# Early gather of the second batch tile into a borrowed buffer, with the first ids loaded by the sync engine and the first tile peeled from the tensor engine's loop

A Trainium2 kernel in raw Bass, reviewed for correctness before it was run.

## The reference

~~~python
import numpy as np
import jax
import jax.numpy as jnp
def _softmax(x, axis=-1):
    return jax.nn.softmax(x, axis=axis)
def _gelu(x):
    return jax.nn.gelu(x, approximate=True)
def _silu(x):
    return jax.nn.silu(x)
def _sigmoid(x):
    return jax.nn.sigmoid(x)
def _layernorm(x, axis=-1, eps=1e-05):
    m = jnp.mean(x, axis=axis, keepdims=True)
    v = jnp.var(x, axis=axis, keepdims=True)
    return (x - m) / jnp.sqrt(v + eps)
def _scatter_add(tgt, idx, src, axis=0):
    return tgt.at[idx].add(src)
def _segment_sum(src, seg, n):
    return jax.ops.segment_sum(src, seg, n)
kernel_name = 'mk_dlrm_tower_d1_rec_r8_456d15'
def setup_inputs(seed: int=0):
    np.random.seed(seed)
    _w = jnp.asarray
    def _rec_inputs():
        import jax
        import jax.numpy as jnp
        _tk = jax.random.key(seed)
        dense_ctx = jax.random.normal(jax.random.fold_in(_tk, 190), (2048, 16), jnp.float32)
        ids = jnp.stack([jax.random.randint(jax.random.fold_in(_tk, 200 + f), (2048,), 0, v, jnp.int32) for f, v in enumerate([1000, 1000, 12500, 1000, 12500, 1250, 1000, 12500, 1000, 125000, 125000, 12500, 12500, 125000, 125000, 125000, 1250, 1000, 12500, 12500, 1000, 1250, 125000, 1250, 1250, 12500, 1000, 125000, 125000, 1000, 125000, 125000, 1250, 1250, 1000, 125000, 1000, 125000, 1000])], axis=1)
        tbl_0 = 0.05 * jax.random.normal(jax.random.fold_in(_tk, 500 + 0), (1000, 16), jnp.float32)
        tbl_1 = 0.05 * jax.random.normal(jax.random.fold_in(_tk, 500 + 1), (1000, 16), jnp.float32)
        tbl_2 = 0.05 * jax.random.normal(jax.random.fold_in(_tk, 500 + 2), (12500, 16), jnp.float32)
        tbl_3 = 0.05 * jax.random.normal(jax.random.fold_in(_tk, 500 + 3), (1000, 16), jnp.float32)
        tbl_4 = 0.05 * jax.random.normal(jax.random.fold_in(_tk, 500 + 4), (12500, 16), jnp.float32)
        tbl_5 = 0.05 * jax.random.normal(jax.random.fold_in(_tk, 500 + 5), (1250, 16), jnp.float32)
        tbl_6 = 0.05 * jax.random.normal(jax.random.fold_in(_tk, 500 + 6), (1000, 16), jnp.float32)
        tbl_7 = 0.05 * jax.random.normal(jax.random.fold_in(_tk, 500 + 7), (12500, 16), jnp.float32)
        tbl_8 = 0.05 * jax.random.normal(jax.random.fold_in(_tk, 500 + 8), (1000, 16), jnp.float32)
        tbl_9 = 0.05 * jax.random.normal(jax.random.fold_in(_tk, 500 + 9), (125000, 16), jnp.float32)
        tbl_10 = 0.05 * jax.random.normal(jax.random.fold_in(_tk, 500 + 10), (125000, 16), jnp.float32)
        tbl_11 = 0.05 * jax.random.normal(jax.random.fold_in(_tk, 500 + 11), (12500, 16), jnp.float32)
        tbl_12 = 0.05 * jax.random.normal(jax.random.fold_in(_tk, 500 + 12), (12500, 16), jnp.float32)
        tbl_13 = 0.05 * jax.random.normal(jax.random.fold_in(_tk, 500 + 13), (125000, 16), jnp.float32)
        tbl_14 = 0.05 * jax.random.normal(jax.random.fold_in(_tk, 500 + 14), (125000, 16), jnp.float32)
        tbl_15 = 0.05 * jax.random.normal(jax.random.fold_in(_tk, 500 + 15), (125000, 16), jnp.float32)
        tbl_16 = 0.05 * jax.random.normal(jax.random.fold_in(_tk, 500 + 16), (1250, 16), jnp.float32)
        tbl_17 = 0.05 * jax.random.normal(jax.random.fold_in(_tk, 500 + 17), (1000, 16), jnp.float32)
        tbl_18 = 0.05 * jax.random.normal(jax.random.fold_in(_tk, 500 + 18), (12500, 16), jnp.float32)
        tbl_19 = 0.05 * jax.random.normal(jax.random.fold_in(_tk, 500 + 19), (12500, 16), jnp.float32)
        tbl_20 = 0.05 * jax.random.normal(jax.random.fold_in(_tk, 500 + 20), (1000, 16), jnp.float32)
        tbl_21 = 0.05 * jax.random.normal(jax.random.fold_in(_tk, 500 + 21), (1250, 16), jnp.float32)
        tbl_22 = 0.05 * jax.random.normal(jax.random.fold_in(_tk, 500 + 22), (125000, 16), jnp.float32)
        tbl_23 = 0.05 * jax.random.normal(jax.random.fold_in(_tk, 500 + 23), (1250, 16), jnp.float32)
        tbl_24 = 0.05 * jax.random.normal(jax.random.fold_in(_tk, 500 + 24), (1250, 16), jnp.float32)
        tbl_25 = 0.05 * jax.random.normal(jax.random.fold_in(_tk, 500 + 25), (12500, 16), jnp.float32)
        tbl_26 = 0.05 * jax.random.normal(jax.random.fold_in(_tk, 500 + 26), (1000, 16), jnp.float32)
        tbl_27 = 0.05 * jax.random.normal(jax.random.fold_in(_tk, 500 + 27), (125000, 16), jnp.float32)
        tbl_28 = 0.05 * jax.random.normal(jax.random.fold_in(_tk, 500 + 28), (125000, 16), jnp.float32)
        tbl_29 = 0.05 * jax.random.normal(jax.random.fold_in(_tk, 500 + 29), (1000, 16), jnp.float32)
        tbl_30 = 0.05 * jax.random.normal(jax.random.fold_in(_tk, 500 + 30), (125000, 16), jnp.float32)
        tbl_31 = 0.05 * jax.random.normal(jax.random.fold_in(_tk, 500 + 31), (125000, 16), jnp.float32)
        tbl_32 = 0.05 * jax.random.normal(jax.random.fold_in(_tk, 500 + 32), (1250, 16), jnp.float32)
        tbl_33 = 0.05 * jax.random.normal(jax.random.fold_in(_tk, 500 + 33), (1250, 16), jnp.float32)
        tbl_34 = 0.05 * jax.random.normal(jax.random.fold_in(_tk, 500 + 34), (1000, 16), jnp.float32)
        tbl_35 = 0.05 * jax.random.normal(jax.random.fold_in(_tk, 500 + 35), (125000, 16), jnp.float32)
        tbl_36 = 0.05 * jax.random.normal(jax.random.fold_in(_tk, 500 + 36), (1000, 16), jnp.float32)
        tbl_37 = 0.05 * jax.random.normal(jax.random.fold_in(_tk, 500 + 37), (125000, 16), jnp.float32)
        tbl_38 = 0.05 * jax.random.normal(jax.random.fold_in(_tk, 500 + 38), (1000, 16), jnp.float32)
        _rk = jax.random.fold_in(_tk, 7)
        W_top1 = 0.0693375 * jax.random.normal(jax.random.fold_in(_tk, 801), (208, 512), jnp.float32)
        W_top2 = 0.0441942 * jax.random.normal(jax.random.fold_in(_tk, 802), (512, 256), jnp.float32)
        W_top3 = 0.0625 * jax.random.normal(jax.random.fold_in(_tk, 803), (256, 1), jnp.float32)
        b_top1 = jnp.zeros((512,), jnp.float32)
        b_top2 = jnp.zeros((256,), jnp.float32)
        return (dense_ctx, ids, tbl_0, tbl_1, tbl_2, tbl_3, tbl_4, tbl_5, tbl_6, tbl_7, tbl_8, tbl_9, tbl_10, tbl_11, tbl_12, tbl_13, tbl_14, tbl_15, tbl_16, tbl_17, tbl_18, tbl_19, tbl_20, tbl_21, tbl_22, tbl_23, tbl_24, tbl_25, tbl_26, tbl_27, tbl_28, tbl_29, tbl_30, tbl_31, tbl_32, tbl_33, tbl_34, tbl_35, tbl_36, tbl_37, tbl_38, W_top1, b_top1, W_top2, b_top2, W_top3)
    dense_ctx, ids, tbl_0, tbl_1, tbl_2, tbl_3, tbl_4, tbl_5, tbl_6, tbl_7, tbl_8, tbl_9, tbl_10, tbl_11, tbl_12, tbl_13, tbl_14, tbl_15, tbl_16, tbl_17, tbl_18, tbl_19, tbl_20, tbl_21, tbl_22, tbl_23, tbl_24, tbl_25, tbl_26, tbl_27, tbl_28, tbl_29, tbl_30, tbl_31, tbl_32, tbl_33, tbl_34, tbl_35, tbl_36, tbl_37, tbl_38, W_top1, b_top1, W_top2, b_top2, W_top3 = _rec_inputs()
    def _L0_rec_setup():
        import jax, jax.numpy as jnp
        import numpy as np
        B, F, D = (512, 39, 16)
        L0, L1 = (128, 128)
        H1 = L0 // 2
        def _cin_layer(h, h0, W, b):
            z = jnp.einsum('bhd,bmd->bhmd', h, h0)
            z = z.reshape(z.shape[0], -1, z.shape[-1])
            y = jnp.einsum('oc,bcd->bod', W, z) + b[None, :, None]
            return jax.nn.relu(y)
        key = jax.random.key(seed)
        k0, k1, k2, k3, k4 = jax.random.split(key, 5)
        x = jax.random.normal(k0, (B, F, D), dtype=jnp.float32)
        W0 = jax.random.normal(k1, (L0, F * F), dtype=jnp.float32) * 0.02
        b0 = jnp.zeros((L0,), dtype=jnp.float32)
        W1 = jax.random.normal(k2, (L1, H1 * F), dtype=jnp.float32) * 0.02
        b1 = jnp.zeros((L1,), dtype=jnp.float32)
        return {'x': x, 'W0': W0, 'b0': b0, 'W1': W1, 'b1': b1}
    _L0_rec_all = _L0_rec_setup()
    _L0_rec_in = {k: v for k, v in _L0_rec_all.items() if k in ('W0', 'b0', 'W1', 'b1')}
    del _L0_rec_all
    return {'dense_ctx': dense_ctx, 'ids': ids, 'tbl_0': tbl_0, 'tbl_1': tbl_1, 'tbl_2': tbl_2, 'tbl_3': tbl_3, 'tbl_4': tbl_4, 'tbl_5': tbl_5, 'tbl_6': tbl_6, 'tbl_7': tbl_7, 'tbl_8': tbl_8, 'tbl_9': tbl_9, 'tbl_10': tbl_10, 'tbl_11': tbl_11, 'tbl_12': tbl_12, 'tbl_13': tbl_13, 'tbl_14': tbl_14, 'tbl_15': tbl_15, 'tbl_16': tbl_16, 'tbl_17': tbl_17, 'tbl_18': tbl_18, 'tbl_19': tbl_19, 'tbl_20': tbl_20, 'tbl_21': tbl_21, 'tbl_22': tbl_22, 'tbl_23': tbl_23, 'tbl_24': tbl_24, 'tbl_25': tbl_25, 'tbl_26': tbl_26, 'tbl_27': tbl_27, 'tbl_28': tbl_28, 'tbl_29': tbl_29, 'tbl_30': tbl_30, 'tbl_31': tbl_31, 'tbl_32': tbl_32, 'tbl_33': tbl_33, 'tbl_34': tbl_34, 'tbl_35': tbl_35, 'tbl_36': tbl_36, 'tbl_37': tbl_37, 'tbl_38': tbl_38, 'W_top1': W_top1, 'b_top1': b_top1, 'W_top2': W_top2, 'b_top2': b_top2, 'W_top3': W_top3, 'L0_rec_W0': _L0_rec_in['W0'], 'L0_rec_b0': _L0_rec_in['b0'], 'L0_rec_W1': _L0_rec_in['W1'], 'L0_rec_b1': _L0_rec_in['b1']}
def reference(dense_ctx, ids, tbl_0, tbl_1, tbl_2, tbl_3, tbl_4, tbl_5, tbl_6, tbl_7, tbl_8, tbl_9, tbl_10, tbl_11, tbl_12, tbl_13, tbl_14, tbl_15, tbl_16, tbl_17, tbl_18, tbl_19, tbl_20, tbl_21, tbl_22, tbl_23, tbl_24, tbl_25, tbl_26, tbl_27, tbl_28, tbl_29, tbl_30, tbl_31, tbl_32, tbl_33, tbl_34, tbl_35, tbl_36, tbl_37, tbl_38, W_top1, b_top1, W_top2, b_top2, W_top3, L0_rec_W0, L0_rec_b0, L0_rec_W1, L0_rec_b1):
    import jax
    import jax.numpy as jnp
    def _L0_rec_ref(x, W0, b0, W1, b1):
        import jax, jax.numpy as jnp
        import numpy as np
        B, F, D = (512, 39, 16)
        L0, L1 = (128, 128)
        H1 = L0 // 2
        def _cin_layer(h, h0, W, b):
            z = jnp.einsum('bhd,bmd->bhmd', h, h0)
            z = z.reshape(z.shape[0], -1, z.shape[-1])
            y = jnp.einsum('oc,bcd->bod', W, z) + b[None, :, None]
            return jax.nn.relu(y)
        h0 = x
        y0 = _cin_layer(h0, h0, W0, b0)
        next_hidden, direct0 = (y0[:, :H1, :], y0[:, H1:, :])
        direct1 = _cin_layer(next_hidden, h0, W1, b1)
        result = jnp.sum(jnp.concatenate([direct0, direct1], axis=1), axis=-1)
        return result
    e = jnp.stack([tbl_0[ids[:, 0]], tbl_1[ids[:, 1]], tbl_2[ids[:, 2]], tbl_3[ids[:, 3]], tbl_4[ids[:, 4]], tbl_5[ids[:, 5]], tbl_6[ids[:, 6]], tbl_7[ids[:, 7]], tbl_8[ids[:, 8]], tbl_9[ids[:, 9]], tbl_10[ids[:, 10]], tbl_11[ids[:, 11]], tbl_12[ids[:, 12]], tbl_13[ids[:, 13]], tbl_14[ids[:, 14]], tbl_15[ids[:, 15]], tbl_16[ids[:, 16]], tbl_17[ids[:, 17]], tbl_18[ids[:, 18]], tbl_19[ids[:, 19]], tbl_20[ids[:, 20]], tbl_21[ids[:, 21]], tbl_22[ids[:, 22]], tbl_23[ids[:, 23]], tbl_24[ids[:, 24]], tbl_25[ids[:, 25]], tbl_26[ids[:, 26]], tbl_27[ids[:, 27]], tbl_28[ids[:, 28]], tbl_29[ids[:, 29]], tbl_30[ids[:, 30]], tbl_31[ids[:, 31]], tbl_32[ids[:, 32]], tbl_33[ids[:, 33]], tbl_34[ids[:, 34]], tbl_35[ids[:, 35]], tbl_36[ids[:, 36]], tbl_37[ids[:, 37]], tbl_38[ids[:, 38]]], axis=1)
    z = _L0_rec_ref(e, L0_rec_W0, L0_rec_b0, L0_rec_W1, L0_rec_b1)
    z = z.reshape(z.shape[0], -1)
    h = jnp.concatenate([z, dense_ctx], axis=1)
    h = jnp.maximum(h @ W_top1 + b_top1, 0.0)
    h = jnp.maximum(h @ W_top2 + b_top2, 0.0)
    y = h @ W_top3
    return y
_drawn_inputs = setup_inputs
def setup_inputs(seed=0):
    import zlib
    import numpy as np
    out = dict(_drawn_inputs(seed))
    spreads = {'b_top1': (0.0, 0.8),
     'b_top2': (0.0, 0.347),
     'L0_rec_b0': (0.0, 0.1),
     'L0_rec_b1': (0.0, 0.1)}
    factors = {'tbl_0': 8.0,
     'tbl_1': 8.0,
     'tbl_2': 8.0,
     'tbl_3': 8.0,
     'tbl_4': 8.0,
     'tbl_5': 8.0,
     'tbl_6': 8.0,
     'tbl_7': 8.0,
     'tbl_8': 8.0,
     'tbl_9': 8.0,
     'tbl_10': 8.0,
     'tbl_11': 8.0,
     'tbl_12': 8.0,
     'tbl_13': 8.0,
     'tbl_14': 8.0,
     'tbl_15': 8.0,
     'tbl_16': 8.0,
     'tbl_17': 8.0,
     'tbl_18': 8.0,
     'tbl_19': 8.0,
     'tbl_20': 8.0,
     'tbl_21': 8.0,
     'tbl_22': 8.0,
     'tbl_23': 8.0,
     'tbl_24': 8.0,
     'tbl_25': 8.0,
     'tbl_26': 8.0,
     'tbl_27': 8.0,
     'tbl_28': 8.0,
     'tbl_29': 8.0,
     'tbl_30': 8.0,
     'tbl_31': 8.0,
     'tbl_32': 8.0,
     'tbl_33': 8.0,
     'tbl_34': 8.0,
     'tbl_35': 8.0,
     'tbl_36': 8.0,
     'tbl_37': 8.0,
     'tbl_38': 8.0,
     'L0_rec_W0': 8.0,
     'L0_rec_W1': 3.801}
    for name, (base, spread) in spreads.items():
        noise = np.random.default_rng([zlib.crc32(name.encode()), seed]).standard_normal(out[name].shape)
        drawn = base * np.exp(spread * noise) if base else spread * noise
        out[name] = jnp.asarray(drawn.astype(out[name].dtype))
    for name, factor in factors.items():
        out[name] = (out[name] * factor).astype(out[name].dtype)
    return out
~~~

## The kernel before

This version passed the check below.

~~~python
from collections import namedtuple
from contextlib import ExitStack
import concourse.bass as bass
import numpy as np
from concourse import mybir
F32 = mybir.dt.float32
F32R = mybir.dt.float32r
I32 = mybir.dt.int32
ALU = mybir.AluOpType
ACT = mybir.ActivationFunctionType
AX_X = mybir.AxisListType.X
P = 128
B, F, D = 2048, 39, 16
H1, OUT = 64, 128
TILES = B // P
HALVES = 2
DH = D // HALVES
COLS = P * DH
BANK = 512
NBANK = COLS // BANK
GROUPS = 3
P0 = GROUPS * F
SHIFT_BASE_STEP = [(0, 0), (35, 5), (4, 22), (0, 5), (28, 0)]
NX = len(SHIFT_BASE_STEP)
XROWS = max(b + s * (GROUPS - 1) for b, s in SHIFT_BASE_STEP) + F
XD = F * D
PIECES = -(-XD // P)
LAST_PIECE = XD - (PIECES - 1) * P
TAIL_PIECES = -(-(XROWS - 2 * F) * D // P)
assert 0 < TAIL_PIECES < PIECES
X_WRITES = 5
RY, RX, UY, VX = 4, 5, 16, 8
UNITS0 = [[(0, 2), (1, 2)], [(1, 4), (2, 4)], [(3, 4)], [(0, 1), (0, 3)]]
UNITS1 = [[(k, j), (k, j + 1)] for k in range(RX) for j in range(0, RY, 2)]
SPLIT_AT0, SPLIT_AT1 = (2,), (1, 3, 6, 8)
def steps_of(units, split_at):
    return [(units[n - 1] if n - 1 in split_at else None, unit)
            for n, unit in enumerate(units) if n not in split_at]
STEPS0, STEPS1 = steps_of(UNITS0, SPLIT_AT0), steps_of(UNITS1, SPLIT_AT1)
REDUCE_AT = 1
NPLAIN, NSPLIT = 3, 2
AHEAD = 1
HID1, HID2 = 512, 256
M1, M2 = HID1 // P, HID2 // P
QB = B // BANK
TILES_PER_Q = TILES // QB
Count = namedtuple("Count", "units plains splits")
def size(steps):
    splits = sum(split is not None for split, _ in steps)
    return Count(len(steps) + splits, len(steps), splits)
def plus(*counts):
    return Count(*(sum(column) for column in zip(*counts)))
def split_units(steps):
    found, formed = [], 0
    for split, _ in steps:
        if split is not None:
            found.append((formed + 1, split))
        formed += 1 if split is None else 2
    return found
C0, C1 = size(STEPS0), size(STEPS1)
PROLOGUE = Count(0, 0, 0)
L0_ODD = C0
L1_EVEN = plus(C0, C0)
L0_EVEN = L1_LAST = plus(C0, C0, C1)
L1_ODD = plus(C0, C0, C1, C0)
PER_TILE = plus(C0, C0, C1, C1)
assert PER_TILE.plains % NPLAIN == 0 and PER_TILE.splits % NSPLIT == 0
def before(i, turn):
    return Count(*(i * per + at for per, at in zip(PER_TILE, turn)))
def products_of(steps, split):
    return sorted(pair for step in steps for pair in (step[0] if split else step[1]) or ())
PLAIN0, SPLIT0 = products_of(STEPS0, False), products_of(STEPS0, True)
PLAIN1, SPLIT1 = products_of(STEPS1, False), products_of(STEPS1, True)
def interaction_kernel(nc, *, dense_t, ids, tables, w0_plain, w0_split, b0, w1_plain, w1_split, b1,
                       wt1, bt1, wt2, bt2, wt3, ident, out):
    with ExitStack() as ctx:
        def sb(name, shape, dt=F32):
            return ctx.enter_context(nc.sbuf_tensor(name, shape, dt))
        def ps(name, shape):
            return ctx.enter_context(nc.psum_tensor(name, shape, F32))
        def sem(name):
            return ctx.enter_context(nc.semaphore(name))
        x_dram = nc.dram_tensor("x_rows", [TILES, 2 * XD + TAIL_PIECES * P, P], F32, kind="Internal").ap()
        y_dram = nc.dram_tensor("y_rows", [TILES, HALVES, H1, COLS], F32, kind="Internal").ap()
        ident_sb = sb("ident_sb", [P, P])
        ids_now = sb("ids_now", [P, F], I32)
        emb = sb("emb", [P, F * D])
        x_stage = sb("x_stage", [P, PIECES, P])
        x_tiles = sb("x_tiles", [P0, NX, COLS])
        s_tiles = sb("s_tiles", [P, HALVES, RX, COLS])
        t_tiles = sb("t_tiles", [P, HALVES, RY, COLS])
        plain_ring = sb("plain_ring", [P, NPLAIN, 2, COLS])
        split_whole = sb("split_whole", [P, 2, COLS])
        high_ring = sb("high_ring", [P, NSPLIT, 2, COLS], F32R)
        low_ring = sb("low_ring", [P, NSPLIT, 2, COLS], F32R)
        l0_out = sb("l0_out", [P, DH + 1, P])
        l1_out = sb("l1_out", [P, DH + 1, P])
        l0_cols = l0_out[:, 0:DH, :].rearrange("p d b -> p (d b)")
        l1_cols = l1_out[:, 0:DH, :].rearrange("p d b -> p (d b)")
        w0_sb = sb("w0_sb", [P0, len(PLAIN0), OUT])
        w0_high = sb("w0_high", [P0, len(SPLIT0), OUT], F32R)
        w0_low = sb("w0_low", [P0, len(SPLIT0), OUT], F32R)
        w1_sb = sb("w1_sb", [P, len(PLAIN1), OUT])
        w1_high = sb("w1_high", [P, len(SPLIT1), OUT], F32R)
        w1_low = sb("w1_low", [P, len(SPLIT1), OUT], F32R)
        b0_sb = sb("b0_sb", [P, 1])
        b1_sb = sb("b1_sb", [P, 1])
        feat_a = sb("feat_a", [P, B])
        feat_b = sb("feat_b", [P, B])
        wt3_sb = sb("wt3_sb", [P, M2])
        bt1_sb = sb("bt1_sb", [P, M1])
        bt2_sb = sb("bt2_sb", [P, M2])
        w0_plain_in = plain_ring[0:P0, 0, :, :].rearrange("p a c -> p (a c)")[:, 0:2 * len(PLAIN0) * OUT]
        w0_plain_in = w0_plain_in.rearrange("p (o n c) -> p o n c", o=2, c=OUT)
        w0_split_in = plain_ring[0:P0, 1, :, :].rearrange("p a c -> p (a c)")[:, 0:2 * len(SPLIT0) * OUT]
        w0_split_in = w0_split_in.rearrange("p (o n c) -> p o n c", o=2, c=OUT)
        w1_split_in = l1_cols[:, 0:len(SPLIT1) * OUT]
        w1_split_in = w1_split_in.rearrange("p (n c) -> p n c", c=OUT)
        wt1_sb = s_tiles[:, 0, 0, :].rearrange("p (a c) -> p a c", c=HID1)
        wt2_sb = s_tiles[:, 0, 1, :].rearrange("p (a c) -> p a c", c=HID2)
        h1_sb = plain_ring[:, 0:2].rearrange("p b m (q c) -> p b (m q) c", c=BANK)
        h2_sb = split_whole[:].rearrange("p b (m c) -> p b m c", c=BANK)
        y_sb = feat_b[0:1, :]
        ps_x = ps("ps_x", [P, HALVES * COLS])
        ps_0 = ps("ps_0", [P, COLS])
        ps_1 = ps("ps_1", [P, COLS])
        head_banks = [acc[:, q * BANK:(q + 1) * BANK]
                      for acc in (ps_x[:, 0:COLS], ps_x[:, COLS:], ps_0, ps_1) for q in range(2)]
        consts_in = sem("consts_in")
        ids_in = sem("ids_in")
        gathered = sem("gathered")
        gather_begun = sem("gather_begun")
        transpose_begun = sem("transpose_begun")
        weights_summed = sem("weights_summed")
        weights_high = sem("weights_high")
        weights_split = sem("weights_split")
        feat_zeroed = sem("feat_zeroed")
        dense_in = sem("dense_in")
        x_transposed = sem("x_transposed")
        x_staged = sem("x_staged")
        x_written = sem("x_written")
        x_loaded = [sem(f"x_loaded{j}") for j in range(NX)]
        s_loaded = [[sem(f"s_loaded{h}_{k}") for k in range(RX)] for h in range(HALVES)]
        t_loaded = [[sem(f"t_loaded{h}_{j}") for j in range(RY)] for h in range(HALVES)]
        y_written = [sem(f"y_written{h}") for h in range(HALVES)]
        units_formed = sem("units_formed")
        highs_formed = sem("highs_formed")
        lows_formed = sem("lows_formed")
        plains_used = sem("plains_used")
        splits_used = sem("splits_used")
        l0_evacuated = sem("l0_evacuated")
        l1_evacuated = sem("l1_evacuated")
        reduced0 = sem("reduced0")
        reduced1 = sem("reduced1")
        head_weights_in = sem("head_weights_in")
        h1_summed = sem("h1_summed")
        h1_ready = sem("h1_ready")
        h2_summed = sem("h2_summed")
        h2_ready = sem("h2_ready")
        y_summed = sem("y_summed")
        y_ready = sem("y_ready")
        y_out = sem("y_out")
        consts = ((ident_sb, ident), (w0_plain_in, w0_plain), (w0_split_in, w0_split), (b0_sb, b0),
                  (w1_split_in, w1_split), (w1_sb, w1_plain), (b1_sb, b1), (wt3_sb, wt3), (bt1_sb, bt1),
                  (bt2_sb, bt2))
        CONSTS_LANDED = 16 * len(consts)
        block = ctx.enter_context(nc.Block())
        def x_view(i, h, j):
            base, step = SHIFT_BASE_STEP[j]
            rows = x_dram[i]
            return bass.AP(rows.tensor, rows.offset + base * (D * P) + h * COLS,
                           [[D * P, F], [step * D * P, GROUPS], [1, COLS]])
        def s_view(i, h, k):
            rows = x_dram[i]
            return bass.AP(rows.tensor, rows.offset + k * (D * P) + h * COLS,
                           [[0, UY], [RX * D * P, VX], [1, COLS]])
        def t_view(i, h, j):
            rows = y_dram[i, h]
            return bass.AP(rows.tensor, rows.offset + j * COLS, [[RY * COLS, UY], [0, VX], [1, COLS]])
        @block.sync
        def _(sp):
            for dst, src in consts:
                sp.dma_start(dst[:], src).then_inc(consts_in, 16)
            sp.wait_ge(feat_zeroed, 1)
            sp.dma_start(feat_b[0:D, :], dense_t).then_inc(dense_in, 16)
            def write_x(i):
                sp.wait_ge(x_staged, i + 1)
                def write(line, first, count, lines=P):
                    to = x_dram[i, line:line + (count - 1) * P + lines].rearrange("(t p) b -> p t b", p=lines)
                    sp.dma_start(to, x_stage[0:lines, first:first + count, :]).then_inc(x_written, 16)
                for copy in range(2):
                    write(copy * XD, 0, PIECES - 1)
                    write(copy * XD + (PIECES - 1) * P, PIECES - 1, 1, LAST_PIECE)
                write(2 * XD, 0, TAIL_PIECES)
            def load_x(i, h, last_use=None):
                written = i * (16 * X_WRITES) + 16 * X_WRITES
                if last_use is not None:
                    sp.wait_ge(units_formed, last_use)
                sp.wait_ge(x_written, written)
                for j in (2, 0, 1, 4, 3):
                    sp.dma_start(x_tiles[:, j, :], x_view(i, h, j)).then_inc(x_loaded[j], 16)
            def load_s(i, h, turn=None):
                for k in range(RX):
                    if turn is not None:
                        sp.wait_ge(units_formed, turn.units + 2 * (k + 1))
                    sp.dma_start(s_tiles[:, h, k, :], s_view(i, h, k)).then_inc(s_loaded[h][k], 16)
            def write_y(i, h):
                sp.wait_ge(l0_evacuated, 2 * i + h + 1)
                sp.dma_start(y_dram[i, h], l0_cols[0:H1, :]).then_inc(y_written[h], 16)
            def load_t(i, h):
                sp.wait_ge(y_written[h], 16 * (i + 1))
                for j in range(RY):
                    sp.dma_start(t_tiles[:, h, j, :], t_view(i, h, j)).then_inc(t_loaded[h][j], 16)
            write_x(0)
            load_x(0, 0)
            load_s(0, 0)
            load_x(0, 1, C0.units)
            write_y(0, 0)
            load_t(0, 0)
            load_s(0, 1)
            write_y(0, 1)
            load_t(0, 1)
            with sp.Fori(0, TILES - 1) as i:
                write_x(i + 1)
                load_x(i + 1, 0, before(i, L1_EVEN).units)
                load_s(i + 1, 0, before(i, L1_EVEN))
                write_y(i + 1, 0)
                load_t(i + 1, 0)
                load_x(i + 1, 1, before(i, L1_ODD).units)
                load_s(i + 1, 1, before(i, L1_ODD))
                write_y(i + 1, 1)
                load_t(i + 1, 1)
            sp.wait_ge(units_formed, before(TILES - 1, L1_LAST).units)
            sp.dma_start(wt1_sb, wt1).then_inc(head_weights_in, 16)
            sp.dma_start(wt2_sb, wt2).then_inc(head_weights_in, 16)
            sp.wait_ge(y_ready, QB)
            sp.dma_start(out.rearrange("b o -> o b"), y_sb).then_inc(y_out, 16)
            sp.wait_ge(y_out, 16)
        @block.gpsimd
        def _(pool):
            def gather(i):
                pool.dma_start(ids_now[:], ids[i]).then_inc(ids_in, 16)
                pool.wait_ge(ids_in, (i + 1) * 16)
                pool.sem_inc(gather_begun, 1)
                for f in range(F):
                    nc.gpsimd.indirect_dma_start(
                        out=emb[:, f * D:(f + 1) * D], out_offset=None, in_=tables[f],
                        in_offset=bass.IndirectOffsetOnAxis(ap=ids_now[:, f:f + 1], axis=0),
                    ).then_inc(gathered, 16)
            gather(0)
            with pool.Fori(1, TILES) as i:
                pool.wait_ge(gathered, i * (16 * F))
                pool.wait_ge(x_transposed, i)
                gather(i)
        @block.tensor
        def _(pe):
            def transpose_x(i):
                pe.wait_ge(gathered, (i + 1) * (16 * F))
                pe.sem_inc(transpose_begun, 1)
                for t in range(PIECES):
                    lines = P if t < PIECES - 1 else LAST_PIECE
                    last = nc.tensor.transpose(ps_x[0:lines, t * P:(t + 1) * P], emb[:, t * P:t * P + lines],
                                               ident_sb[:])
                last.then_inc(x_transposed, 1)
            def plain(acc, unit, weights, order, slot, rows, first, last):
                for n, pair in enumerate(unit):
                    for q in range(COLS // BANK):
                        cols = slice(q * BANK, (q + 1) * BANK)
                        mm = nc.tensor.matmul(acc[:, cols], weights[:, order.index(pair), :],
                                              plain_ring[0:rows, slot, n, cols],
                                              start=(first and n == 0), stop=(last and n == len(unit) - 1))
                mm.then_inc(plains_used, 1)
            def split(acc, unit, high, low, order, slot, rows, last):
                for n, pair in enumerate(unit):
                    passes = ((high, high_ring), (low, high_ring), (high, low_ring))
                    for m, (weights, ring) in enumerate(passes):
                        for q in range(COLS // BANK):
                            cols = slice(q * BANK, (q + 1) * BANK)
                            mm = nc.tensor.matmul(acc[:, cols], weights[:, order.index(pair), :],
                                                  ring[0:rows, slot, n, cols], start=False,
                                                  stop=(last and n == len(unit) - 1 and m == 2))
                mm.then_inc(splits_used, 1)
            def layer(acc, steps, rows, weights, orders, done, turn):
                whole, high, low = weights
                plains = splits = units = 0
                for step, (split_unit, plain_unit) in enumerate(steps):
                    end = step == len(steps) - 1
                    units += 1 if split_unit is None else 2
                    pe.wait_ge(units_formed, done.units + units)
                    plain(acc, plain_unit, whole, orders[0], (turn.plains + plains) % NPLAIN, rows,
                          step == 0, end and split_unit is None)
                    plains += 1
                    if split_unit is not None:
                        pe.wait_ge(lows_formed, done.splits + (splits + 1))
                        split(acc, split_unit, high, low, orders[1], (turn.splits + splits) % NSPLIT, rows, end)
                        splits += 1
            def layer0(i, turn):
                layer(ps_0, STEPS0, P0, (w0_sb, w0_high, w0_low), (PLAIN0, SPLIT0), before(i, turn), turn)
            def layer1(i, turn):
                layer(ps_1, STEPS1, P, (w1_sb, w1_high, w1_low), (PLAIN1, SPLIT1), before(i, turn), turn)
            pe.wait_ge(consts_in, CONSTS_LANDED)
            transpose_x(0)
            pe.wait_ge(weights_split, 2)
            layer0(0, PROLOGUE)
            with pe.Fori(0, TILES - 1) as i:
                pe.wait_ge(l0_evacuated, i * HALVES + 1)
                layer0(i, L0_ODD)
                pe.wait_ge(x_staged, i + 1)
                transpose_x(i + 1)
                pe.wait_ge(l1_evacuated, i * HALVES + 1)
                layer1(i, L1_EVEN)
                pe.wait_ge(l0_evacuated, i * HALVES + 2)
                layer0(i, L0_EVEN)
                pe.wait_ge(l1_evacuated, i * HALVES + 2)
                layer1(i, L1_ODD)
            i = TILES - 1
            pe.wait_ge(l0_evacuated, i * HALVES + 1)
            layer0(i, L0_ODD)
            pe.wait_ge(l1_evacuated, i * HALVES + 1)
            layer1(i, L1_EVEN)
            pe.wait_ge(l1_evacuated, i * HALVES + 2)
            layer1(i, L1_LAST)
            def head1(q):
                cols = slice(q * BANK, (q + 1) * BANK)
                pe.wait_ge(reduced0, TILES_PER_Q * HALVES * (q + 1) + 1)
                pe.wait_ge(reduced1, TILES_PER_Q * HALVES * (q + 1) + 1)
                for m in range(M1):
                    if q > 0:
                        pe.wait_ge(h1_ready, M1 * (q - 1) + m + 1)
                    for kt, feat in enumerate((feat_a, feat_b)):
                        last = nc.tensor.matmul(head_banks[m], wt1_sb[:, kt, m * P:(m + 1) * P], feat[:, cols],
                                                start=(kt == 0), stop=(kt == 1))
                    last.then_inc(h1_summed, 1)
            def head2(q):
                pe.wait_ge(h1_ready, M1 * (q + 1))
                for m in range(M2):
                    if q > 0:
                        pe.wait_ge(h2_ready, M2 * (q - 1) + m + 1)
                    for kt in range(M1):
                        last = nc.tensor.matmul(head_banks[M1 + m], wt2_sb[:, kt, m * P:(m + 1) * P],
                                                h1_sb[:, q % 2, kt, :], start=(kt == 0), stop=(kt == M1 - 1))
                    last.then_inc(h2_summed, 1)
            def head3(q):
                pe.wait_ge(h2_ready, M2 * (q + 1))
                if q == 0:
                    pe.wait_ge(l1_evacuated, TILES * HALVES + 1)
                else:
                    pe.wait_ge(y_ready, q)
                for kt in range(M2):
                    last = nc.tensor.matmul(head_banks[M1 + M2][0:1, :], wt3_sb[:, kt:kt + 1],
                                            h2_sb[:, q % 2, kt, :], start=(kt == 0), stop=(kt == M2 - 1))
                last.then_inc(y_summed, 1)
            pe.wait_ge(dense_in, 16)
            pe.wait_ge(head_weights_in, 32)
            pe.wait_ge(x_staged, TILES)
            pe.wait_ge(l0_evacuated, TILES * HALVES)
            for q in range(QB + 2):
                if q < QB:
                    head1(q)
                if 1 <= q <= QB:
                    head2(q - 1)
                if q >= 2:
                    head3(q - 2)
        @block.scalar
        def _(act):
            def stage_x(i):
                act.wait_ge(x_transposed, i + 1)
                whole = (PIECES - 1) * P
                nc.scalar.activation(x_stage[:, 0:PIECES - 1, :].rearrange("p t b -> p (t b)"), ps_x[:, 0:whole],
                                     ACT.Copy)
                nc.scalar.activation(x_stage[0:LAST_PIECE, PIECES - 1, :], ps_x[0:LAST_PIECE, whole:whole + P],
                                     ACT.Copy).then_inc(x_staged, 1)
            def highs(steps, rows, i, turn, which):
                done = before(i, turn)
                for order, (formed, unit) in list(enumerate(split_units(steps)))[which]:
                    act.wait_ge(units_formed, done.units + formed)
                    if not isinstance(done.splits, int) or done.splits + order >= NSPLIT:
                        act.wait_ge(splits_used, done.splits + (order + 1 - NSPLIT))
                    nc.scalar.activation(high_ring[0:rows, (turn.splits + order) % NSPLIT, 0:len(unit), :],
                                         split_whole[0:rows, 0:len(unit), :], ACT.Copy).then_inc(highs_formed, 1)
            def highs0(i, turn):
                highs(STEPS0, P0, i, turn, slice(None))
            def highs1(i, turn, which):
                highs(STEPS1, P, i, turn, which)
            def evacuate0(i, turn):
                act.wait_ge(splits_used, before(i, turn).splits + C0.splits)
                nc.scalar.activation(l0_cols, ps_0[:], ACT.Relu, bias=b0_sb[:]).then_inc(l0_evacuated, 1)
            def evacuate1(i, turn):
                act.wait_ge(splits_used, before(i, turn).splits + C1.splits)
                nc.scalar.activation(l1_cols, ps_1[:], ACT.Relu, bias=b1_sb[:]).then_inc(l1_evacuated, 1)
            act.sem_inc(l1_evacuated, 1)
            act.wait_ge(consts_in, CONSTS_LANDED)
            nc.scalar.activation(w1_high[:], w1_split_in, ACT.Copy).then_inc(weights_high, 1)
            act.wait_ge(weights_summed, 2)
            nc.scalar.activation(w0_high[:], w0_split_in[:, 0, :, :], ACT.Copy).then_inc(weights_high, 1)
            stage_x(0)
            highs0(0, PROLOGUE)
            act.wait_ge(reduced0, 1)
            evacuate0(0, PROLOGUE)
            with act.Fori(0, TILES - 1) as i:
                highs0(i, L0_ODD)
                highs1(i, L1_EVEN, slice(0, AHEAD))
                act.wait_ge(y_written[0], (i + 1) * 16)
                act.wait_ge(reduced0, i * HALVES + 2)
                evacuate0(i, L0_ODD)
                act.wait_ge(x_written, (i + 1) * (16 * X_WRITES))
                stage_x(i + 1)
                highs1(i, L1_EVEN, slice(AHEAD, None))
                act.wait_ge(reduced1, i * HALVES + 1)
                evacuate1(i, L1_EVEN)
                highs0(i, L0_EVEN)
                highs1(i, L1_ODD, slice(0, AHEAD))
                act.wait_ge(y_written[1], (i + 1) * 16)
                act.wait_ge(reduced0, i * HALVES + 3)
                evacuate0(i, L0_EVEN)
                highs1(i, L1_ODD, slice(AHEAD, None))
                act.wait_ge(reduced1, i * HALVES + 2)
                evacuate1(i, L1_ODD)
            i = TILES - 1
            highs0(i, L0_ODD)
            highs1(i, L1_EVEN, slice(0, AHEAD))
            act.wait_ge(y_written[0], (i + 1) * 16)
            act.wait_ge(reduced0, i * HALVES + 2)
            evacuate0(i, L0_ODD)
            highs1(i, L1_EVEN, slice(AHEAD, None))
            act.wait_ge(reduced1, i * HALVES + 1)
            evacuate1(i, L1_EVEN)
            highs1(i, L1_LAST, slice(None))
            act.wait_ge(reduced1, i * HALVES + 2)
            evacuate1(i, L1_LAST)
            def take1(q):
                if q >= 2:
                    act.wait_ge(h2_summed, M2 * (q - 1))
                for m in range(M1):
                    act.wait_ge(h1_summed, M1 * q + m + 1)
                    nc.scalar.activation(h1_sb[:, q % 2, m, :], head_banks[m], ACT.Relu,
                                         bias=bt1_sb[:, m:m + 1]).then_inc(h1_ready, 1)
            def take2(q):
                if q >= 2:
                    act.wait_ge(y_summed, q - 1)
                for m in range(M2):
                    act.wait_ge(h2_summed, M2 * q + m + 1)
                    nc.scalar.activation(h2_sb[:, q % 2, m, :], head_banks[M1 + m], ACT.Relu,
                                         bias=bt2_sb[:, m:m + 1]).then_inc(h2_ready, 1)
            for q in range(QB + 1):
                if q < QB:
                    take1(q)
                if q >= 1:
                    take2(q - 1)
        @block.vector
        def _(dve):
            def form(out, unit, left, right, done):
                def operand(tiles, indices):
                    if len(set(indices)) == 1:
                        one = tiles[:, indices[0], :].unsqueeze(1)
                        return one if len(indices) == 1 else one.broadcast_to([one.shape[0], 2, COLS])
                    return tiles[:, indices[0]:indices[1] + 1:indices[1] - indices[0], :]
                nc.vector.tensor_tensor(out[:, 0:len(unit), :], operand(left, [a for a, _ in unit]),
                                        operand(right, [b for _, b in unit]), ALU.mult).then_inc(units_formed, 1)
            def layer(steps, rows, left, right, done, turn, arrived, between=()):
                plains = splits = 0
                for step, (split_unit, plain_unit) in enumerate(steps):
                    if split_unit is not None:
                        arrived(split_unit)
                        if not isinstance(done.splits, int) or done.splits + splits >= 1:
                            dve.wait_ge(lows_formed, done.splits + splits)
                        form(split_whole[0:rows], split_unit, left, right, done)
                    arrived(plain_unit)
                    if not isinstance(done.plains, int) or done.plains + plains >= NPLAIN:
                        dve.wait_ge(plains_used, done.plains + (plains + 1 - NPLAIN))
                    form(plain_ring[0:rows, (turn.plains + plains) % NPLAIN], plain_unit, left, right, done)
                    plains += 1
                    if split_unit is not None:
                        n = len(split_unit)
                        slot = (turn.splits + splits) % NSPLIT
                        splits += 1
                        dve.wait_ge(highs_formed, done.splits + splits)
                        nc.vector.tensor_tensor(low_ring[0:rows, slot, 0:n, :], split_whole[0:rows, 0:n, :],
                                                high_ring[0:rows, slot, 0:n, :].bitcast(F32),
                                                ALU.subtract).then_inc(lows_formed, 1)
                    if step >= REDUCE_AT and step - REDUCE_AT < len(between):
                        between[step - REDUCE_AT]()
            def layer0(i, turn, tile, h):
                waited = set()
                def arrived(unit):
                    for j in sorted({j for pair in unit for j in pair} - waited):
                        dve.wait_ge(x_loaded[j], (tile * HALVES + h + 1) * 16)
                        waited.add(j)
                layer(STEPS0, P0, x_tiles, x_tiles, before(i, turn), turn, arrived)
            def layer1(i, turn, h, between=()):
                waited = set()
                def arrived(unit):
                    for k, j in unit:
                        if ("s", k) not in waited:
                            dve.wait_ge(s_loaded[h][k], (i + 1) * 16)
                        if ("t", j) not in waited:
                            dve.wait_ge(t_loaded[h][j], (i + 1) * 16)
                        waited.update((("s", k), ("t", j)))
                layer(STEPS1, P, s_tiles[:, h], t_tiles[:, h], before(i, turn), turn, arrived, between)
            def reduce_dims(rows, result, i, h, start, done):
                if h == 0:
                    dve.wait_ge(done, i * HALVES + start)
                    rows, result = rows[:, 0:DH, :], rows[:, DH, :]
                else:
                    dve.wait_ge(done, i * HALVES + 1 + start)
                nc.vector.tensor_reduce(result, rows.rearrange("p d b -> p b d"), AX_X, ALU.add).then_inc(done, 1)
            def reduce0(i, h):
                dve.wait_ge(l0_evacuated, i * HALVES + h + 1)
                reduce_dims(l0_out[H1:P], feat_b[H1:P, bass.ds(i * P, P)], i, h, 1, reduced0)
            def reduce1(i, h):
                dve.wait_ge(l1_evacuated, i * HALVES + h + 2)
                reduce_dims(l1_out[:], feat_a[:, bass.ds(i * P, P)], i, h, 1, reduced1)
            nc.vector.memset(feat_b[0:H1, :], 0.0).then_inc(feat_zeroed, 1)
            dve.wait_ge(consts_in, CONSTS_LANDED)
            nc.vector.tensor_tensor(w0_sb[:], w0_plain_in[:, 0], w0_plain_in[:, 1], ALU.add).then_inc(weights_summed, 1)
            nc.vector.tensor_tensor(w0_split_in[:, 0], w0_split_in[:, 0], w0_split_in[:, 1],
                                    ALU.add).then_inc(weights_summed, 1)
            dve.wait_ge(weights_high, 1)
            nc.vector.tensor_tensor(w1_low[:], w1_split_in, w1_high[:].bitcast(F32), ALU.subtract)\
                .then_inc(weights_split, 1)
            dve.wait_ge(weights_high, 2)
            nc.vector.tensor_tensor(w0_low[:], w0_split_in[:, 0], w0_high[:].bitcast(F32), ALU.subtract)\
                .then_inc(weights_split, 1)
            dve.wait_ge(weights_split, 2)
            dve.sem_inc(reduced1, 1)
            dve.sem_inc(reduced0, 1)
            layer0(0, PROLOGUE, 0, 0)
            layer0(0, L0_ODD, 0, 1)
            reduce0(0, 0)
            layer1(0, L1_EVEN, 0, (lambda: reduce0(0, 1),))
            layer0(0, L0_EVEN, 1, 0)
            layer1(0, L1_ODD, 1, (lambda: reduce1(0, 0), lambda: reduce0(1, 0)))
            with dve.Fori(1, TILES - 1) as i:
                layer0(i, L0_ODD, i, 1)
                layer1(i, L1_EVEN, 0, (lambda: reduce1(i - 1, 1), lambda: reduce0(i, 1)))
                layer0(i, L0_EVEN, i + 1, 0)
                layer1(i, L1_ODD, 1, (lambda: reduce1(i, 0), lambda: reduce0(i + 1, 0)))
            i = TILES - 1
            layer0(i, L0_ODD, i, 1)
            layer1(i, L1_EVEN, 0, (lambda: reduce1(i - 1, 1), lambda: reduce0(i, 1)))
            layer1(i, L1_LAST, 1, (lambda: reduce1(i, 0),))
            reduce1(i, 1)
            for q in range(QB):
                dve.wait_ge(y_summed, q + 1)
                nc.vector.tensor_copy(y_sb[:, q * BANK:(q + 1) * BANK],
                                      head_banks[M1 + M2][0:1, :]).then_inc(y_ready, 1)
def shifts(j, r):
    base, step = SHIFT_BASE_STEP[j]
    return [(r + base + step * g) % F for g in range(GROUPS)]
def layer0_rows():
    pairs = PLAIN0 + SPLIT0
    forward = np.full((P0, len(pairs)), -1)
    backward = np.full((P0, len(pairs)), -1)
    seen = set()
    for n, (a, b) in enumerate(pairs):
        for r in range(F):
            for g, (h, m) in enumerate(zip(shifts(a, r), shifts(b, r))):
                if (min(h, m), max(h, m)) in seen:
                    continue
                seen.add((min(h, m), max(h, m)))
                forward[r * GROUPS + g, n] = h * F + m
                if h != m:
                    backward[r * GROUPS + g, n] = m * F + h
    assert len(seen) == F * (F + 1) // 2
    return forward, backward
def layer1_rows():
    pairs = PLAIN1 + SPLIT1
    place = np.full((P, len(pairs)), -1)
    for p in range(P):
        u, v = divmod(p, VX)
        for n, (k, j) in enumerate(pairs):
            if RX * v + k < F:
                place[p, n] = (RY * u + j) * F + RX * v + k
    return place
def rows_or_zero(w, place):
    laid = np.zeros(place.shape + (w.shape[0],), w.dtype)
    laid[place >= 0] = w.T[place[place >= 0]]
    return laid
def kernel(**inputs):
    import concourse.bacc as bacc
    from concourse.bass_utils import run_bass_kernel_spmd
    a = {name: np.asarray(x) for name, x in inputs.items()}
    forward, backward = layer0_rows()
    w0 = np.stack([rows_or_zero(a["L0_rec_W0"], place) for place in (forward, backward)], axis=1)
    w1 = rows_or_zero(a["L0_rec_W1"], layer1_rows())
    w_top1 = np.zeros((P, 2, HID1), a["W_top1"].dtype)
    w_top1[:, 0] = a["W_top1"][H1:H1 + OUT]
    w_top1[0:D, 1] = a["W_top1"][H1 + OUT:]
    w_top1[H1:, 1] = a["W_top1"][0:H1]
    arrays = {
        "dense_t": a["dense_ctx"].T,
        "ids": a["ids"].reshape(TILES, P, F),
        "w0_plain": w0[:, :, :len(PLAIN0)],
        "w0_split": w0[:, :, len(PLAIN0):],
        "b0": a["L0_rec_b0"].reshape(P, 1),
        "w1_plain": w1[:, :len(PLAIN1)],
        "w1_split": w1[:, len(PLAIN1):],
        "b1": a["L0_rec_b1"].reshape(P, 1),
        "wt1": w_top1,
        "bt1": a["b_top1"].reshape(M1, P).T,
        "wt2": a["W_top2"].reshape(M1, P, HID2).transpose(1, 0, 2),
        "bt2": a["b_top2"].reshape(M2, P).T,
        "wt3": a["W_top3"].reshape(M2, P).T,
        "ident": np.eye(P, dtype=np.float32),
    }
    arrays |= {f"tbl_{f}": a[f"tbl_{f}"] for f in range(F)}
    arrays = {f"in_{name}": np.ascontiguousarray(x) for name, x in arrays.items()}
    nc = bacc.Bacc("TRN2", target_bir_lowering=False, num_devices=1)
    aps = {name: nc.dram_tensor(name, x.shape, mybir.dt.from_np(x.dtype), kind="ExternalInput").ap()
           for name, x in arrays.items()}
    out = nc.dram_tensor("out_y", (B, 1), F32, kind="ExternalOutput").ap()
    names = ("dense_t", "ids", "w0_plain", "w0_split", "b0", "w1_plain", "w1_split", "b1", "wt1", "bt1", "wt2", "bt2", "wt3", "ident")
    interaction_kernel(nc, tables=[aps[f"in_tbl_{f}"] for f in range(F)], out=out,
                       **{name: aps[f"in_{name}"] for name in names})
    result = run_bass_kernel_spmd(nc, [arrays], core_ids=[0])
    return result.results[0]["out_y"]
~~~

## The change

The change overlaps the embedding gather of tile 1 with that of tile 0, so the tensor engine no longer waits for it in the first trip. The ids of tiles 0 and 1 are loaded at the start from the sync queue into `ids_now` and `ids_1`. Tile 1 is gathered into `emb_1`, a view of the layer-1 output buffer, and is counted on its own semaphore. Tiles 2 to 15 keep the single-buffer scheme in `emb`, and the tensor engine handles tile 0's body outside its loop so that it can read `emb_1`.

~~~diff
--- before.py
+++ after.py
@@ -83,9 +83,10 @@
         x_dram = nc.dram_tensor("x_rows", [TILES, 2 * XD + TAIL_PIECES * P, P], F32, kind="Internal").ap()
         y_dram = nc.dram_tensor("y_rows", [TILES, HALVES, H1, COLS], F32, kind="Internal").ap()
         ident_sb = sb("ident_sb", [P, P])
         ids_now = sb("ids_now", [P, F], I32)
-        emb = sb("emb", [P, F * D])
+        ids_1 = sb("ids_1", [P, F], I32)
+        emb = sb("emb", [P, XD])
         x_stage = sb("x_stage", [P, PIECES, P])
         x_tiles = sb("x_tiles", [P0, NX, COLS])
         s_tiles = sb("s_tiles", [P, HALVES, RX, COLS])
         t_tiles = sb("t_tiles", [P, HALVES, RY, COLS])
@@ -115,8 +116,9 @@
         w0_split_in = plain_ring[0:P0, 1, :, :].rearrange("p a c -> p (a c)")[:, 0:2 * len(SPLIT0) * OUT]
         w0_split_in = w0_split_in.rearrange("p (o n c) -> p o n c", o=2, c=OUT)
         w1_split_in = l1_cols[:, 0:len(SPLIT1) * OUT]
         w1_split_in = w1_split_in.rearrange("p (n c) -> p n c", c=OUT)
+        emb_1 = l1_cols[:, 0:XD]
         wt1_sb = s_tiles[:, 0, 0, :].rearrange("p (a c) -> p a c", c=HID1)
         wt2_sb = s_tiles[:, 0, 1, :].rearrange("p (a c) -> p a c", c=HID2)
         h1_sb = plain_ring[:, 0:2].rearrange("p b m (q c) -> p b (m q) c", c=BANK)
         h2_sb = split_whole[:].rearrange("p b (m c) -> p b m c", c=BANK)
@@ -127,9 +129,11 @@
         head_banks = [acc[:, q * BANK:(q + 1) * BANK]
                       for acc in (ps_x[:, 0:COLS], ps_x[:, COLS:], ps_0, ps_1) for q in range(2)]
         consts_in = sem("consts_in")
         ids_in = sem("ids_in")
+        first_ids_in = [sem("ids_0_in"), sem("ids_1_in")]
         gathered = sem("gathered")
+        gathered_1 = sem("gathered_1")
         gather_begun = sem("gather_begun")
         transpose_begun = sem("transpose_begun")
         weights_summed = sem("weights_summed")
         weights_high = sem("weights_high")
@@ -178,8 +182,10 @@
             rows = y_dram[i, h]
             return bass.AP(rows.tensor, rows.offset + j * COLS, [[RY * COLS, UY], [0, VX], [1, COLS]])
         @block.sync
         def _(sp):
+            for i, to in enumerate((ids_now, ids_1)):
+                sp.dma_start(to[:], ids[i]).then_inc(first_ids_in[i], 16)
             for dst, src in consts:
                 sp.dma_start(dst[:], src).then_inc(consts_in, 16)
             sp.wait_ge(feat_zeroed, 1)
             sp.dma_start(feat_b[0:D, :], dense_t).then_inc(dense_in, 16)
@@ -237,30 +243,32 @@
             sp.dma_start(out.rearrange("b o -> o b"), y_sb).then_inc(y_out, 16)
             sp.wait_ge(y_out, 16)
         @block.gpsimd
         def _(pool):
-            def gather(i):
-                pool.dma_start(ids_now[:], ids[i]).then_inc(ids_in, 16)
-                pool.wait_ge(ids_in, (i + 1) * 16)
+            def gather(ids_of_tile, to, done):
                 pool.sem_inc(gather_begun, 1)
                 for f in range(F):
                     nc.gpsimd.indirect_dma_start(
-                        out=emb[:, f * D:(f + 1) * D], out_offset=None, in_=tables[f],
-                        in_offset=bass.IndirectOffsetOnAxis(ap=ids_now[:, f:f + 1], axis=0),
-                    ).then_inc(gathered, 16)
-            gather(0)
-            with pool.Fori(1, TILES) as i:
-                pool.wait_ge(gathered, i * (16 * F))
+                        out=to[:, f * D:(f + 1) * D], out_offset=None, in_=tables[f],
+                        in_offset=bass.IndirectOffsetOnAxis(ap=ids_of_tile[:, f:f + 1], axis=0),
+                    ).then_inc(done, 16)
+            pool.wait_ge(first_ids_in[0], 16)
+            gather(ids_now, emb, gathered)
+            pool.wait_ge(first_ids_in[1], 16)
+            pool.wait_ge(weights_split, 2)
+            gather(ids_1, emb_1, gathered_1)
+            with pool.Fori(2, TILES) as i:
                 pool.wait_ge(x_transposed, i)
-                gather(i)
+                pool.dma_start(ids_now[:], ids[i]).then_inc(ids_in, 16)
+                pool.wait_ge(ids_in, (i - 1) * 16)
+                gather(ids_now, emb, gathered)
         @block.tensor
         def _(pe):
-            def transpose_x(i):
-                pe.wait_ge(gathered, (i + 1) * (16 * F))
+            def transpose_x(rows):
                 pe.sem_inc(transpose_begun, 1)
                 for t in range(PIECES):
                     lines = P if t < PIECES - 1 else LAST_PIECE
-                    last = nc.tensor.transpose(ps_x[0:lines, t * P:(t + 1) * P], emb[:, t * P:t * P + lines],
+                    last = nc.tensor.transpose(ps_x[0:lines, t * P:(t + 1) * P], rows[:, t * P:t * P + lines],
                                                ident_sb[:])
                 last.then_inc(x_transposed, 1)
             def plain(acc, unit, weights, order, slot, rows, first, last):
                 for n, pair in enumerate(unit):
@@ -298,22 +306,27 @@
                 layer(ps_0, STEPS0, P0, (w0_sb, w0_high, w0_low), (PLAIN0, SPLIT0), before(i, turn), turn)
             def layer1(i, turn):
                 layer(ps_1, STEPS1, P, (w1_sb, w1_high, w1_low), (PLAIN1, SPLIT1), before(i, turn), turn)
             pe.wait_ge(consts_in, CONSTS_LANDED)
-            transpose_x(0)
+            pe.wait_ge(gathered, 16 * F)
+            transpose_x(emb)
             pe.wait_ge(weights_split, 2)
             layer0(0, PROLOGUE)
-            with pe.Fori(0, TILES - 1) as i:
+            def tile(i, next_rows, next_gathered, count):
                 pe.wait_ge(l0_evacuated, i * HALVES + 1)
                 layer0(i, L0_ODD)
                 pe.wait_ge(x_staged, i + 1)
-                transpose_x(i + 1)
+                pe.wait_ge(next_gathered, count)
+                transpose_x(next_rows)
                 pe.wait_ge(l1_evacuated, i * HALVES + 1)
                 layer1(i, L1_EVEN)
                 pe.wait_ge(l0_evacuated, i * HALVES + 2)
                 layer0(i, L0_EVEN)
                 pe.wait_ge(l1_evacuated, i * HALVES + 2)
                 layer1(i, L1_ODD)
+            tile(0, emb_1, gathered_1, 16 * F)
+            with pe.Fori(1, TILES - 1) as i:
+                tile(i, emb, gathered, (i + 1) * (16 * F))
             i = TILES - 1
             pe.wait_ge(l0_evacuated, i * HALVES + 1)
             layer0(i, L0_ODD)
             pe.wait_ge(l1_evacuated, i * HALVES + 1)
~~~

## The check

The check is the build for the chip, then a run in the instruction-level simulator with its race detector on. The run must end, and the outputs must be finite and agree with the reference within bounds. The ways it can end:

A. it passes
B. a data race: two accesses to the same memory (SBUF, PSUM or DRAM) that nothing orders, a PSUM bank conflict among them
C. a semaphore race: a wait that different increments can meet, or an increment or clear that is not ordered with a wait and can change what the wait sees
D. deadlock or hang: instructions wait on each other for ever, whether the build finds the cycle, the simulator stops, or the run times out
E. NaN or inf turns up in an output or on the way
F. wrong values: finite, but they differ from the reference by more than the check allows
G. a read of memory that was never written or still holds another tile's data, or an access out of bounds
H. the build refuses the kernel: no space, an operand or instruction that the hardware rules do not allow, or a check of the builder such as low-precision accumulation
I. the chip stops the program with an error

## The review, before the run

**The borrowed buffer, `emb_1 = l1_cols[:, 0:XD]`.** This place deserves the least trust. `XD` is 624 and `l1_cols` has 1024 columns, so the view fits. It does not touch row `DH`, which holds the partial sums.

- Earlier users: `w1_split_in` fills all 1024 columns (8 split pairs × 128). The SP constant DMA writes it, ACT reads it for `w1_high`, and DVE reads it for `w1_low`.
- DVE waits for `consts_in` and `weights_high` 1 before `w1_low`, which increments `weights_split`. The other increment comes from `w0_low`.
- Pool executes `pool.wait_ge(weights_split, 2)` before the second gather. Both increments are needed, so the DMA write and both reads are ordered before it.
- Later user: the first `evacuate1(0, L1_EVEN)` writes `l1_cols`. ACT runs `stage_x(1)` before it, and that waits for `x_transposed` 2, the completion of the transposes that read `emb_1`. No earlier instruction writes or reduces `l1_out`.

**`emb`.**
- Tile 0 is gathered first. PE waits `gathered` 16·39 = 624 and transposes, so `x_transposed` becomes 1.
- Tile 1 comes from `emb_1`, which makes it 2.
- Pool's trip i = 2 waits `x_transposed` 2, stricter than the 1 it needs. Trip i = 3 waits 3, which means tile 2 has left `emb`. The same holds up to trip 15.

**`ids_now`.** The removed `pool.wait_ge(gathered, ...)` looks dangerous, because the reload could overwrite ids that an indirect DMA still needs.
- The reload now follows `pool.wait_ge(x_transposed, i)`. PE reaches that increment only after waiting for the full `gathered` count of the previous gather into `emb`.
- At i = 2 this covers tile 0's 39 gathers. At i = 3 it covers tile 2's. The order is transitive but complete.
- `ids_1` is written once and read by one gather.

**Counts.**
- `gathered` receives tile 0 and tiles 2..15, which is 15 groups of 624. PE waits 1 group, then `(i + 1) * (16 * F)` for i = 1..14, which is 2..15 groups. Tile i + 1 is exactly group i + 1.
- No later group can help an earlier wait, since gather(2) starts only after `x_transposed` 2.
- `gathered_1` receives 39 × 16 = 624 and PE waits 624. Both gathers may be in flight together, and the separate semaphore keeps their increments apart.
- `ids_in`: trip i = 2 waits 16 and trip 15 waits 224, matching 14 loads. Each `first_ids_in` semaphore has one DMA and a wait for 16.

**Deadlock.** Pool's second gather depends on `weights_split`, which needs only constants, ACT and DVE. PE's `tile(0)` needs `gathered_1`. Pool's trip 2 needs the transposes of `tile(0)`. `stage_x(1)` precedes the layer-1 evacuation in ACT as before. No cycle appears.

**Peeled PE body.** `tile(0, emb_1, gathered_1, 16 * F)` passes a Python integer, so `before(0, turn)` yields plain integers. The PE `layer` has no branch on the type of the count. Trips 0, 1..14 and the epilogue for 15 cover all 16 tiles. The slot phases come from `turn` and do not change. The waits still precede `sem_inc(transpose_begun, 1)`.

**Reads of unwritten memory.** The 39 slices of 16 columns cover 0..623. The five transposes read 4 × 128 + 112 = 624 columns.

**PSUM.** The write to `ps_x` is still guarded by `pe.wait_ge(x_staged, i + 1)`, so banks are used as before.

**Build limits.** `ids_1` adds 156 bytes per partition. The named tensors sum to about 209.7 kB against roughly 213 kB usable (the Trainium skill's SBUF page gives about 208 KiB). Three more semaphores give 58 in the kernel. All indexing is on 2-D access patterns with unit inner step, and `i - 1` on a loop value is already used in the vector loop.

**SWDGE load.** Up to 78 indirect DMAs can be outstanding instead of 39. At about 9 descriptors per engine per side, that is about 702 per engine, a small residual risk.

**Numerics.** No arithmetic changed.

Chances: A 0.91, B 0.03, C 0.015, D 0.015, E 0.002, F 0.008, G 0.005, H 0.012, I 0.003.

Forecast: A.

## The result

The version passed the check.

## An earlier try

An earlier version of this change failed with a semaphore race:

~~~text
SemaphoreRace: PE (I-703) waits for semaphore $104 gathered >= 624, which can be met by Pool (I-328) (incremented it to 16), Pool (I-331) (incremented it to 32), Pool (I-334) (incremented it to 48), Pool (I-337) (incremented it to 64), Pool (I-340) (incremented it to 80), Pool (I-343) (incremented it to 96), Pool (I-346) (incremented it to 112), Pool (I-349) (incremented it to 128), Pool (I-352) (incremented it to 144), Pool (I-355) (incremented it to 160), Pool (I-358) (incremented it to 176), Pool (I-361) (incremented it to 192), Pool (I-364) (incremented it to 208), Pool (I-367) (incremented it to 224), Pool (I-370) (incremented it to 240), Pool (I-373) (incremented it to 256), Pool (I-376) (incremented it to 272), Pool (I-379) (incremented it to 288), Pool (I-382) (incremented it to 304), Pool (I-385) (incremented it to 320), Pool (I-388) (incremented it to 336), Pool (I-391) (incremented it to 352), Pool (I-394) (incremented it to 368), Pool (I-397) (incremented it to 384), Pool (I-400) (incremented it to 400), Pool (I-403) (incremented it to 416), Pool (I-406) (incremented it to 432), Pool (I-409) (incremented it to 448), Pool (I-412) (incremented it to 464), Pool (I-415) (incremented it to 480), Pool (I-418) (incremented it to 496), Pool (I-421) (incremented it to 512), Po [cut]
~~~

From that version to this one:

~~~diff
--- before.py
+++ after.py
@@ -132,6 +132,7 @@
         ids_in = sem("ids_in")
         first_ids_in = [sem("ids_0_in"), sem("ids_1_in")]
         gathered = sem("gathered")
+        gathered_1 = sem("gathered_1")
         gather_begun = sem("gather_begun")
         transpose_begun = sem("transpose_begun")
         weights_summed = sem("weights_summed")
@@ -243,27 +244,26 @@
             sp.wait_ge(y_out, 16)
         @block.gpsimd
         def _(pool):
-            def gather(ids_of_tile, to):
+            def gather(ids_of_tile, to, done):
                 pool.sem_inc(gather_begun, 1)
                 for f in range(F):
                     nc.gpsimd.indirect_dma_start(
                         out=to[:, f * D:(f + 1) * D], out_offset=None, in_=tables[f],
                         in_offset=bass.IndirectOffsetOnAxis(ap=ids_of_tile[:, f:f + 1], axis=0),
-                    ).then_inc(gathered, 16)
+                    ).then_inc(done, 16)
             pool.wait_ge(first_ids_in[0], 16)
-            gather(ids_now, emb)
+            gather(ids_now, emb, gathered)
             pool.wait_ge(first_ids_in[1], 16)
             pool.wait_ge(weights_split, 2)
-            gather(ids_1, emb_1)
+            gather(ids_1, emb_1, gathered_1)
             with pool.Fori(2, TILES) as i:
                 pool.wait_ge(x_transposed, i)
                 pool.dma_start(ids_now[:], ids[i]).then_inc(ids_in, 16)
                 pool.wait_ge(ids_in, (i - 1) * 16)
-                gather(ids_now, emb)
+                gather(ids_now, emb, gathered)
         @block.tensor
         def _(pe):
-            def transpose_x(i, rows=emb):
-                pe.wait_ge(gathered, (i + 1) * (16 * F))
+            def transpose_x(rows):
                 pe.sem_inc(transpose_begun, 1)
                 for t in range(PIECES):
                     lines = P if t < PIECES - 1 else LAST_PIECE
@@ -307,23 +307,25 @@
             def layer1(i, turn):
                 layer(ps_1, STEPS1, P, (w1_sb, w1_high, w1_low), (PLAIN1, SPLIT1), before(i, turn), turn)
             pe.wait_ge(consts_in, CONSTS_LANDED)
-            transpose_x(0)
+            pe.wait_ge(gathered, 16 * F)
+            transpose_x(emb)
             pe.wait_ge(weights_split, 2)
             layer0(0, PROLOGUE)
-            def tile(i, next_rows=emb):
+            def tile(i, next_rows, next_gathered, count):
                 pe.wait_ge(l0_evacuated, i * HALVES + 1)
                 layer0(i, L0_ODD)
                 pe.wait_ge(x_staged, i + 1)
-                transpose_x(i + 1, next_rows)
+                pe.wait_ge(next_gathered, count)
+                transpose_x(next_rows)
                 pe.wait_ge(l1_evacuated, i * HALVES + 1)
                 layer1(i, L1_EVEN)
                 pe.wait_ge(l0_evacuated, i * HALVES + 2)
                 layer0(i, L0_EVEN)
                 pe.wait_ge(l1_evacuated, i * HALVES + 2)
                 layer1(i, L1_ODD)
-            tile(0, emb_1)
+            tile(0, emb_1, gathered_1, 16 * F)
             with pe.Fori(1, TILES - 1) as i:
-                tile(i)
+                tile(i, emb, gathered, (i + 1) * (16 * F))
             i = TILES - 1
             pe.wait_ge(l0_evacuated, i * HALVES + 1)
             layer0(i, L0_ODD)
~~~

## Why

**One semaphore per gather in flight.** Pool issues `gather(ids_now, emb, gathered)` and later `gather(ids_1, emb_1, gathered_1)`. Between them stand only the waits on `first_ids_in[1]` and `weights_split`. Neither depends on PE or on the first gather having landed, so the two gathers can overlap.

PE waits for tile 0 with `pe.wait_ge(gathered, 16 * F)`, that is 39 × 16 = 624. Only tile 0's 39 increments can reach that count at that point. Tile 1 has its own 624 on `gathered_1`.

The earlier try decides this point. It counted both gathers on `gathered`, and the race detector refused "PE (I-703) waits for semaphore $104 gathered >= 624". In that version the wait was `(i + 1) * (16 * F)`, which is 624 for tile 0 and 1248 for tile 1, so the refused wait is tile 0's. An increment from tile 1 could stand in for a missing one from tile 0, and the transposes would then read `emb` before it was complete. The page on DMA bandwidth and descriptors in the Trainium skill describes the same effect: two DMAs in flight on one semaphore can satisfy a wait before the earlier one has landed.

**Later groups on `gathered`.** Tiles 2 to 15 still share it, without overlap. Pool's trip i begins with `pool.wait_ge(x_transposed, i)`. PE makes that increment only after passing its wait for the previous group. With tile 1 gone, PE's loop must wait `(i + 1) * (16 * F)` for tile i + 1. Trip 1 waits 1248, which is tiles 0 and 2.

Had the count been `(i + 2)`, PE's trip 1 would wait for 1872 before its transposes. Pool's trip 3, which supplies the third group, waits for `x_transposed` 3 before its gather, and those same transposes supply that increment. Each would wait for the other (not run).

**The borrowed buffer.** `emb_1` lies over `w1_split_in`, whose 8 × 128 columns are written by a constant DMA and read for `w1_high` and `w1_low`. `pool.wait_ge(weights_split, 2)` puts the gather after all three. Without that line the gather could overwrite weights still being read (not run).

At the other end, the first `evacuate1(0, L1_EVEN)` overwrites the buffer. ACT runs `stage_x(1)` first, and that waits for `x_transposed` 2, the end of the transposes that read `emb_1`. The wait on `splits_used` inside `evacuate1` points the same way, because PE runs that layer after those transposes.

**`ids_now`.** The old loop waited on `gathered` before reloading the ids. That wait is gone, but `x_transposed` i implies it: PE counted the last gather that used `ids_now` complete before transposing. Placing the reload above the `x_transposed` wait would leave no wait on that gather's completion before it (not run).

**What stays open.** The printed race message is cut before any increment that can be tied to tile 1, so its full list is not seen. The step to the passing version also moved the PE waits out of `transpose_x`, with the same count for tile 0 and a count one group (624) lower for tiles 2 to 15. No run isolates the `weights_split` wait or the dropped Pool wait; their roles are read from the code.

## On a chip

Up to 78 indirect DMAs can now be queued from Pool with no wait on their completion, against 39 before. The Trainium skill's page on debugging hangs lists too many descriptors for the SBUF carveout on the Pool queue as a cause of hangs, so a chip run still has to show that this load fits. No chip run is shown.

## The review in hindsight

The forecast was right. The step that decided it was the count of groups on `gathered`: "No later group can help an earlier wait, since gather(2) starts only after `x_transposed` 2", followed by "Both gathers may be in flight together, and the separate semaphore keeps their increments apart." The earlier try failed for want of exactly that separate semaphore.

The review also took the deleted Pool wait as a real suspicion and closed it through `x_transposed`. It bounded both ends of the loan of `l1_cols` by named waits.

There is no real flaw in the chain. The figure for outstanding indirect DMAs was rightly left as a residual risk, since no wait in the kernel keeps it below 78.

## What to carry to other kernels

When a change lets two DMA groups overlap, check every wait on their semaphore: if a count can be reached with increments from the later group, give each group in flight its own semaphore. After moving one group away, recount the waits that remain on the old one.

When a buffer is borrowed, name the wait that ends its former use and the wait that precedes its next use. When a wait is deleted, find the remaining wait that implies it.
